# A change to a kernel

A Trainium2 kernel in raw Bass. Each change is traced through the code before it is run; then its result is given, and at the end why.

## The inputs

From the reference program:

~~~python
kernel_name = 'mk_decoder_preln_d2_seqx_r4_f83c89'
~~~

The reference program's inputs, by name, type and shape:

~~~text
x: float32 [16, 256, 256]
ctx_1024: float32 [16, 77, 256]
L0_attn_Wq_w: float32 [256, 256]
L0_attn_Wq_b: float32 [256]
L0_attn_Wk_w: float32 [256, 256]
L0_attn_Wk_b: float32 [256]
L0_attn_Wv_w: float32 [256, 256]
L0_attn_Wv_b: float32 [256]
L0_attn_convq_w: float32 [256, 256, 3]
L0_attn_convq_b: float32 [256]
L0_attn_convk_w: float32 [256, 256, 3]
L0_attn_convk_b: float32 [256]
L0_attn_qproj_w: float32 [256, 512]
L0_attn_qproj_b: float32 [256]
L0_attn_kproj_w: float32 [256, 512]
L0_attn_kproj_b: float32 [256]
L0_attn_tau1_w: float32 [512, 1, 3]
L0_attn_tau1_b: float32 [512]
L0_attn_tau2_w: float32 [16, 512, 1]
L0_attn_tau2_b: float32 [16]
L0_attn_del1_w: float32 [512, 1, 3]
L0_attn_del1_b: float32 [512]
L0_attn_del2_w: float32 [16, 512, 1]
L0_attn_del2_b: float32 [16]
L0_attn_out_w: float32 [256, 256]
L0_attn_out_b: float32 [256]
L0_xattn_Wq: float32 [256, 256]
L0_xattn_bq: float32 [256]
L0_xattn_Wk: float32 [256, 256]
L0_xattn_bk: float32 [256]
L0_xattn_Wv: float32 [256, 256]
L0_xattn_bv: float32 [256]
L0_xattn_Wp: float32 [256, 256]
L0_xattn_bp: float32 [256]
L0_ffn_W_router: float32 [8, 256]
L0_ffn_b_router: float32 [8]
L0_ffn_experts_inter: float32 [8, 256, 1024]
L0_ffn_experts_out: float32 [8, 1024, 256]
L1_attn_Wq: float32 [256, 256]
L1_attn_Wk: float32 [256, 256]
L1_attn_Wv: float32 [256, 256]
L1_attn_Wo: float32 [256, 256]
L1_xattn_w_cq: float32 [256]
L1_xattn_b_cq: float32 []
L1_xattn_w_c: float32 [256]
L1_xattn_b_c: float32 []
L1_xattn_w_q: float32 [256]
L1_xattn_b_q: float32 []
L1_xattn_W_l: float32 [256, 1024]
L1_xattn_b_l: float32 [256]
L1_ffn_gate_query: float32 [16, 256]
L1_ffn_log_temp: float32 []
L1_ffn_w1: float32 [16, 256, 1024]
L1_ffn_b1: float32 [16, 1024]
L1_ffn_w2: float32 [16, 1024, 256]
L1_ffn_b2: float32 [16, 256]
~~~

## The kernel

This version passes the check below. Parts that the changes do not touch are left out, as marked.

~~~python
from contextlib import ExitStack
import numpy as np
import concourse.bass as bass
from concourse import mybir
F32 = mybir.dt.float32
F16 = mybir.dt.float16
U32 = mybir.dt.uint32
ALU = mybir.AluOpType
ACT = mybir.ActivationFunctionType
AX = mybir.AxisListType
P = 128
B, S, D = 16, 256, 256
NT = S // P
TILES = B * NT
KT = D // P
H, DH = 16, 16
HP = H // 2
CTX = 77
TAPS = 3
# ... lines 20 to 45 left out
    def wait(self, n=None):
# ... lines 47 to 62 left out
        self.before, self.now = before, now
# ... lines 64 to 69 left out
def stagger(eng, twins, front, half):
# ... lines 71 to 74 left out
    first, second, last = (Turn(n, n + 1) for n in (0, 1, B // 2 - 1))
    front(twins[0], first)
    both(first, second, None)
    with eng.Fori(1, B // 2 - 1) as i:
        this = Turn(i, eng.snap(i + 1))
        both(this, Turn(this.now, eng.snap(i + 2)), Turn(i - 1, i))
    both(last, None, Turn(last.before - 1, last.before))
# ... lines 82 to 87 stand in the diff
    i = np.arange(P)
    c = {}
    c["ident"] = np.eye(P)
    taps = np.ones((P, 3, P))
    taps[:, 1, 0] = 0
    taps[:, 2, P - 1] = 0
    c["taps"] = taps.reshape(P, -1)
    blk = (i[:, None] // DH == i[None, :] // DH)
# ... lines 96 to 101 stand in the diff
    inv = np.float32(10000.0) ** (-np.arange(half, dtype=np.float32) / np.float32(half))
    pos = np.arange(S, dtype=np.float32)
    ang = (pos[:, None] * inv[None, :]).astype(np.float32)
    for name, f in (("rope_cos", np.cos), ("rope_sin", np.sin)):
        c[name] = f(ang).reshape(NT, P, half).transpose(1, 0, 2).reshape(P, -1)
# ... lines 107 to 124 left out
COL_AT, COL_COLS = columns([
    ("dw", 2 * KT * 2 * TAPS), ("dw_b", 2 * KT * 2), ("q_b", KT), ("k_b", KT), ("cq_b", KT), ("ck_b", KT),
    ("w_cq", KT), ("w_c", KT), ("w_q", KT)])
WA_AT, WA_COLS = columns([
# ... lines 129 to 135 stand in the diff
    with ExitStack() as ctx:
        sig = Signals(nc, ctx)
        raw = ctx.enter_context(nc.sbuf_tensor("fold_raw", [P, WA_COLS], F32))
        mid = ctx.enter_context(nc.sbuf_tensor("fold_mid", [P, 2 * KT * TAPS * D], F32))
        lb = ctx.enter_context(nc.sbuf_tensor("fold_lb", [P, 2 * KT * 3 * P], F32))
        cb = ctx.enter_context(nc.sbuf_tensor("fold_cb", [P, 2 * KT * P], F32))
        banks = mem.banks
        first = WB_AT["x_q"][0]
        def w(name):
            a, z = WA_AT[name]
            return raw[:, a:z]
        mid_v = mid[:, :].rearrange("p (s h k o) -> p s h k o", s=2, h=KT, k=TAPS)
        lb_v = lb[:, :].rearrange("p (s h v t) -> p s h v t", s=2, h=KT, v=3)
# ... lines 149 to 155 stand in the diff
                sp.dma_start(mem.consts[:, :], dram["consts"]).then_inc(sig["small_loaded"], 16)
                sp.dma_start(mem.cols[:, :], dram["cols"]).then_inc(sig["small_loaded"], 16)
                sp.dma_start(mem.bias[:, :], dram["bias"].broadcast_to([P, BIAS_COLS])).then_inc(sig["small_loaded"], 16)
                sp.dma_start(raw[:, WA_COLS // 2:], dram["wa"][:, WA_COLS // 2:]).then_inc(sig["k_loaded"], 16)
                sp.dma_start(mem.x[:, :], dram["x"]).then_inc(sig["x_loaded"], 16)
                sp.dma_start(mem.wb[:, 0:first], dram["wb"][:, 0:first]).then_inc(sig["wb_loaded"], 16)
                sp.dma_start(mem.wb[:, first:], dram["wb"][:, first:]).then_inc(mem.sig["later_weights"], 16)
# ... lines 163 to 166 left out
                sp.wait_ge(sig["wb_loaded"], 16)
            @block.tensor
            def _(pe):
                n = 0
                for s, (side, fold, bias) in enumerate(sides):
                    pe.wait_ge(sig[side + "_loaded"], 16)
# ... lines 173 to 186 left out
                for s, (side, fold, bias) in enumerate(sides):
                    proj = tiles(w(side + "_in"), KT)
                    for k in range(TAPS):
                        for jh in range(KT):
                            if m >= 4:
                                pe.wait_ge(sig["fold_copied"], m - 3)
# ... lines 193 to 196 left out
                            mm.then_inc(sig["fold_made"], 1)
# ... lines 198 to 212 left out
            def _(dve):
# ... lines 214 to 217 left out
                for s, (side, fold, bias) in enumerate(sides):
                    dve.wait_ge(sig[side + "_loaded"], 16)
# ... lines 220 to 231 left out
                for s, side in enumerate("qk"):
                    a = COL_AT[side + "_b"][0]
                    c = COL_AT[f"c{side}_b"][0]
# ... lines 235 to 237 left out
                                                None, ALU.mult)
# ... lines 239 to 249 stand in the diff
                            if m >= FOLDS // 2:
                                for t in range(4):
# ... lines 252 to 257 stand in the diff
                        dve.tensor_tensor(tiles(bias[:, :])[:, t, :], banks[4 + 2 * s + t][:, 0:D],
                                          mem.row("a_" + side), ALU.add)
            @block.gpsimd
            def _(pool):
# ... lines 262 to 268 left out
                for p in range(2):
                    qs, ks = (t[p][:, :].rearrange("p (a c) -> p a c", c=STACK) for t in (mem.q_stack, mem.k_stack))
                    va = mem.v_aug[p][:, :].rearrange("p (a c) -> p a c", c=32)
# ... lines 272 to 278 stand in the diff
    with ExitStack() as ctx:
        sig = Signals(nc, ctx)
# ... lines 281 to 302 left out
            def _(act):
                act.wait_ge(sig["var_ready"], 1)
                act.activation(std, b, ACT.Sqrt).then_inc(sig["std_ready"], 1)
# ... lines 306 to 332 left out
def transpose_stack(pe, mem, out, stack, t):
    v = stack[:, :].rearrange("p (t c s) -> p t c s", t=NT, s=2 * STACK)
    o = out.bitcast(F16)
    for c in range(HP):
        ins = pe.transpose(o[:, c * P:(c + 1) * P], v[:, t, c, :], mem.ident16[:, :])
    return ins
# ... lines 339 to 346 stand in the diff
            return a.rearrange("p (h d) -> p h d", d=DH)
        def fp16_bank(bank):
            return bank.bitcast(F16).rearrange("p (c t) -> p c t", c=HP)
        probs = [ctx.enter_context(nc.sbuf_tensor(f"a_probs{i}", [P, 4 * S], F32)) for i in range(4)]
        twins = []
        for p in range(2):
            def sb(name, cols, dt=F32):
                return ctx.enter_context(nc.sbuf_tensor(f"a_{name}{p}", [P, cols], dt))
# ... lines 355 to 359 left out
            u.xn = sb("xn", W2)
# ... lines 361 to 363 left out
            u.td = sb("td", NT * 2 * H)
            u.nm = sb("nm", NT * H)
            u.q_t, u.k_t = sb("q_t", HP * S, F16), sb("k_t", HP * S, F16)
# ... lines 367 to 372 stand in the diff
            u.qt_v, u.kt_v = (t[:, :].rearrange("p (c t) -> p c t", t=S) for t in (u.q_t, u.k_t))
# ... lines 374 to 376 left out
            u.o_bank = [u.high, u.low]
# ... lines 378 to 380 left out
        with nc.Block() as block:
            @block.tensor
            def _(pe):
                def turn_x(u, i):
                    pe.wait_ge(u["xn_ready"], i.now)
# ... lines 386 to 418 stand in the diff
                    pe.wait_ge(u["q_stack_ready"], now)
                    transpose_stack(pe, mem, u.high, u.q_stack, 0).then_inc(u["q_t_made0"], 1)
                    transpose_stack(pe, mem, u.ring_bank[0], u.q_stack, 1).then_inc(u["q_t_made1"], 1)
                    pe.wait_ge(u["k_stack_ready"], now)
                    transpose_stack(pe, mem, u.ring_bank[1], u.k_stack, 0).then_inc(u["k_t_made0"], 1)
                    transpose_stack(pe, mem, u.low, u.k_stack, 1).then_inc(u["k_t_made1"], 1)
                def rows(u, i, s):
# ... lines 426 to 430 left out
                    for p in range(2):
                        if s:
                            pe.wait_ge(u["max_taken"], i.count(16, 2 * s - 1 + p))
                        part = slice(STACK * p, STACK * (p + 1))
# ... lines 435 to 439 left out
                def turn_again(u, i):
                    pe.wait_ge(u["neg_max_ready"], i.now)
                    transpose_stack(pe, mem, u.high, u.q_stack, 0).then_inc(u["q_again_made0"], 1)
                    transpose_stack(pe, mem, u.low, u.q_stack, 1).then_inc(u["q_again_made1"], 1)
                def columns_of_scores(u, i, w, j, c):
# ... lines 445 to 452 left out
                    for p in range(2):
                        if c >= 2:
                            pe.wait_ge(u["exp_done"], i.count(16, 2 * c - 3 + p))
                        part = slice(STACK * p, STACK * (p + 1))
# ... lines 457 to 461 left out
                def weigh(u, i, g):
                    bk = u.o_bank[g % 2]
# ... lines 464 to 466 left out
                    for kt in range(NT):
                        for r in range(4):
                            c, p = 2 * g + r // 2, r % 2
                            mm = pe.matmul(bk[32 * r:32 * r + 32, 0:S], u.v_v[:, kt, 4 * g + r, :],
                                           probs[c % 4][:, (p * NT + kt) * S:(p * NT + kt + 1) * S],
                                           start=kt == 0, stop=kt == NT - 1, tile_position=(0, 32 * r),
                                           skip_group_check=True)
# ... lines 474 to 483 left out
                def turn_o(u, i):
                    pe.wait_ge(u["on_ready"], i.now)
                    transpose_entry(pe, mem, u.low, u.on[:, :]).then_inc(u["on_transposed"], 1)
# ... lines 487 to 493 left out
                def front(w, j):
                    turn_x(w, j)
                    project_v(w, j)
                    for side in range(2):
# ... lines 498 to 505 stand in the diff
                        turn_x(w, j)
# ... lines 507 to 511 left out
                            project_qk(w, j, n // 4, n // 2 % 2, n % 2)
                    if w:
# ... lines 514 to 524 stand in the diff
                            weigh(u, i, c // 2 - 1)
                    weigh(u, i, 3)
# ... lines 527 to 531 left out
                stagger(pe, twins, front, half)
            @block.scalar
# ... lines 534 to 545 stand in the diff
                                             scale=mem.cols[:, dwc + TAPS * c:dwc + TAPS * c + 1])
                    ins.then_inc(u["first_tap"], 1)
# ... lines 548 to 553 stand in the diff
                def high_queries(u, i):
                    act.wait_ge(u["qs_ready"], i.now)
                    act.wait_ge(u["q_again_made1"], i.before)
                    act.activation(u.qst[:, :, 0:2 * DH].rearrange("p a (r d) -> p a r d", r=2),
                                   heads(u.qs[:, :]).unsqueeze(2).to_broadcast([P, NT * H, 2, DH]), ACT.Copy
# ... lines 559 to 564 left out
                def copy_again(u, i):
                    act.wait_ge(u["q_again_made0"], i.now)
                    act.activation(u.qt_v[:, :, 0:P], fp16_bank(u.high), ACT.Copy).then_inc(u["q_again_ready0"], 1)
# ... lines 568 to 577 left out
                def copy_o(u, i):
                    act.wait_ge(u["on_transposed"], i.now)
                    act.activation(u.on_t[:, :], u.low, ACT.Copy).then_inc(u["on_t_copied"], 1)
                def front(w, j):
# ... lines 582 to 587 stand in the diff
                def half(u, i, w, j, w_before):
                    if w:
                        pad_x(w, j)
# ... lines 591 to 596 stand in the diff
                        exp_td(w, j)
                    exponentials(u, i, 2)
# ... lines 599 to 609 left out
            def _(pool):
                def high_keys(u, i):
                    pool.wait_ge(u["k_ready"], i.now)
                    pool.wait_ge(u["k_t_made1"], i.before)
                    settle(pool, sig)
                    for r in (0, 2 * DH):
                        ins = pool.tensor_copy(u.kst[:, :, r:r + DH], heads(u.kf[:, :]))
                    ins.then_inc(u["k_hi"], 1)
                with pool.Fori(0, B // 2) as i:
                    this = Turn(i, pool.snap(i + 1))
                    for u in twins:
                        high_keys(u, this)
# ... lines 622 to 629 stand in the diff
                        dve.wait_ge(u["first_tap"], i.now)
                    k = 1 + part // 2
                    for c in range(4 * (part % 2), 4 * (part % 2) + 4):
                        w = dwc + TAPS * c + k
                        ins = dve.scalar_tensor_tensor(out=u.dw_v[:, c, :], in0=u.xp[:, (c // 2) % 2, k:k + S],
# ... lines 635 to 641 left out
                def take_v(u, i):
                    dve.wait_ge(u["v_made"], i.now)
# ... lines 644 to 648 left out
                def take_qk(u, i):
                    dve.wait_ge(u["k_made"], i.now)
                    dve.wait_ge(u["on_transposed"], i.before)
                    dve.tensor_tensor(u.kf[:, :], u.ring_bank[1], mem.bias_k[:, :], ALU.add).then_inc(u["k_ready"], 1)
                    dve.wait_ge(u["q_made"], i.now)
                    dve.tensor_tensor(u.qf[:, :], u.ring_bank[0], mem.bias_q[:, :], ALU.add).then_inc(u["q_ready"], 1)
                def take_td(u, i):
                    dve.wait_ge(u["td_made"], i.now)
# ... lines 657 to 675 left out
                def stack_keys(u, i):
# ... lines 677 to 682 left out
                    dve.tensor_tensor(kd[:, :, :, C_DELTA + 1], deltas, kd[:, :, :, C_DELTA],
                                      ALU.subtract).then_inc(u["k_stack_ready"], 1)
                def stack_queries(u, i):
                    dve.wait_ge(u["q_hi"], i.now)
                    dve.memset(u.qst[:, :, C_MAX:C_MAX + 2], 0.0)
                    dve.tensor_tensor(u.qst[:, :, 2 * DH:3 * DH], heads(u.qs[:, :]), u.qst[:, :, 0:DH],
                                      ALU.subtract).then_inc(u["q_stack_ready"], 1)
# ... lines 690 to 701 left out
                def stack_maxima(u, i):
# ... lines 703 to 705 left out
                    dve.tensor_tensor(u.qst[:, :, C_MAX + 1], u.nm[:, :], u.qst[:, :, C_MAX],
                                      ALU.subtract).then_inc(u["neg_max_ready"], 1)
                def copy_again(u, i):
                    dve.wait_ge(u["q_again_made1"], i.now)
                    dve.tensor_copy(u.qt_v[:, :, P:2 * P], fp16_bank(u.low)).then_inc(u["q_again_ready1"], 1)
# ... lines 711 to 713 left out
                def update(u, i):
                    residual_add(dve, sig, mem, i.before * 2 + u.p, i.now, u["out_made"], u.high,
                                 mem.row("a_out"), order, u.tmp[:, :]).then_inc(u["x_updated"], 1)
# ... lines 717 to 722 stand in the diff
                    take_qk(w, j)
# ... lines 724 to 728 left out
                    order.restart()
# ... lines 730 to 735 stand in the diff
                    copy_again(u, i)
# ... lines 737 to 760 left out
def divide_by_sums(dve, u, now, order, o_bank, rec, on, floor=None):
# ... lines 762 to 775 left out
def cross_attention(nc, mem, dram):
    with ExitStack() as ctx:
        sig = Signals(nc, ctx)
        NX = P + 8
        w_q, w_kv, w_o = (tiles(mem.w(n), KT) for n in ("x_q", "x_kv", "x_out"))
# ... lines 781 to 783 left out
        for p in range(2):
            def sb(name, cols, dt=F32):
                return ctx.enter_context(nc.sbuf_tensor(f"b_{name}{p}", [P, cols], dt))
            u = Twin(sig, p)
            u.bank = mem.banks[4 * p:4 * p + 4]
            u.xn, u.q = sb("xn", W2), sb("q", W2)
# ... lines 790 to 797 left out
        with nc.Block() as block:
            @block.sync
            def _(sp):
                with sp.Fori(0, B // 2) as i:
                    for u in twins:
                        sp.wait_ge(u["kv_projected"], i)
                        sp.dma_start(u.c_t[:, :], dram["ctx_t"][bass.ds((i * 2 + u.p) * P, P), :]
                                     ).then_inc(u["ctx_loaded"], 16)
            @block.tensor
            def _(pe):
                pe.wait_ge(mem.sig["later_weights"], 16)
                with pe.Fori(0, B // 2) as i:
# ... lines 810 to 817 left out
                    for u in twins:
                        pe.wait_ge(u["xn_ready"], now)
                        pe.wait_ge(u["o_t_ready"], i)
                        transpose_entry(pe, mem, u.bank[1], u.xn[:, :]).then_inc(u["xn_transposed"], 1)
# ... lines 822 to 957 left out
def routed_experts(nc, mem, dram):
    xs, ys = dram["slots_in"], dram["slots_out"]
    with ExitStack() as ctx:
        def sb(name, cols, dt=F32, c=ctx):
            return c.enter_context(nc.sbuf_tensor("c_" + name, [P, cols], dt))
# ... lines 963 to 973 left out
def router_logits(nc, mem, xnorm, logits):
    with ExitStack() as ctx:
        sig = Signals(nc, ctx)
        xn, xn_t = ([ctx.enter_context(nc.sbuf_tensor(f"c_{n}{p}", [P, W2], F32)) for p in range(2)]
                    for n in ("xn", "xn_t"))
        bank, w_r, xt_v = mem.banks, tiles(mem.w("router"), KT), [tiles(t[:, :], KT) for t in xn_t]
# ... lines 980 to 998 left out
            def _(act):
                with act.Fori(0, B // 2) as i:
                    now = act.snap(i + 1)
                    for p in range(2):
                        act.wait_ge(sig[f"xn_transposed{p}"], now)
                        act.wait_ge(sig[f"logits_made{p}"], i)
                        act.activation(xn_t[p][:, :], bank[p], ACT.Copy).then_inc(sig[f"xn_t_ready{p}"], 1)
            @block.gpsimd
            def _(pool):
                with pool.Fori(0, B // 2) as i:
                    now = pool.snap(i + 1)
                    for p in range(2):
                        pool.wait_ge(sig[f"xn_ready{p}"], now)
                        settle(pool, sig)
                        pool.tensor_copy(xnorm[:, bass.ds((i * 2 + p) * W2, W2)], xn[p][:, :]
                                         ).then_inc(sig[f"xn_kept{p}"], 1)
# ... lines 1015 to 1032 left out
def choose_experts(nc, mem, logits, idx, gidx, wgt):
    with ExitStack() as ctx:
        sig = Signals(nc, ctx)
        NE = TILES * E0
        def sb(name, cols):
            return ctx.enter_context(nc.sbuf_tensor("c_" + name, [P, cols], F32))
# ... lines 1039 to 1044 left out
        bank = mem.banks
# ... lines 1046 to 1052 left out
        with nc.Block() as block:
            @block.scalar
            def _(act):
                act.wait_ge(sig["shifted"], 1)
                act.activation(w[:, :], w[:, :], ACT.Exp).then_inc(sig["exp_done"], 1)
            @block.tensor
            def _(pe):
                pe.wait_ge(sig["chosen_ready"], 1)
                pe.matmul(bank[0][:, 0:NE], mem.const("before"), chosen[:, :], start=True, stop=True)
                pe.matmul(bank[1][:, 0:NE], mem.const("taps")[:, 0:P], chosen[:, :], start=True,
                          stop=True).then_inc(sig["counted"], 1)
            @block.vector
            def _(dve):
# ... lines 1066 to 1070 left out
                dve.tensor_tensor(v(w), v(logits), wide(red), ALU.subtract).then_inc(sig["shifted"], 1)
# ... lines 1072 to 1113 left out
def scatter_rows(nc, mem, dram, xnorm, idx):
    with ExitStack() as ctx:
        sig = Signals(nc, ctx)
        with nc.Block() as block:
            @block.gpsimd
            def _(pool):
                n = 0
                pool.wait_ge(mem.sig["slots_cleared"], 16)
                for k in range(2):
                    for t in range(TILES):
                        pool.indirect_dma_start(dram["slots_in"], bass.IndirectOffsetOnAxis(ap=idx[k][:, t:t + 1], axis=0),
# ... lines 1125 to 1134 stand in the diff
            step(p, Turn(eng.snap(i * 2 + p), eng.snap(i * 2 + p + 1)), 2)
    for p in range(2):
        step(p, Turn(count - 2 + p, count - 1 + p), 1 - p)
def expert_blocks(nc, mem, dram):
# ... lines 1139 to 1141 left out
    with ExitStack() as ctx:
        sig = Signals(nc, ctx)
        def sb(name, cols, dt=F32):
            return ctx.enter_context(nc.sbuf_tensor("c_" + name, [P, cols], dt))
        raw1, raw2, xg = sb("raw1", KT * F0), sb("raw2", IT * D), sb("xg", CT * D)
        w1 = [sb("w1" + s, KT * F0, F16) for s in ("hi", "lo")]
        w2 = [[sb(f"w2{s}{p}", IT * D, F16) for s in ("hi", "lo")] for p in range(2)]
# ... lines 1149 to 1152 left out
        bank = mem.banks
# ... lines 1154 to 1156 left out
        with nc.Block() as block:
            @block.sync
            def _(sp):
                def load(p, e, more):
                    sp.wait_ge(sig["turned"], e.count(4, 0))
                    sp.dma_start(tiles(xg[:, :], CT), dram["slots_in"][bass.ds(e.before * CAP0, CAP0), :]
                                 .rearrange("(c p) d -> p c d", p=P)).then_inc(sig["x_loaded"], 16)
                    sp.wait_ge(sig["w1_split"], e.before)
                    sp.dma_start(raw1[:, :], dram["e0_w1"][bass.ds(e.before * P, P), :]).then_inc(sig["w1_loaded"], 16)
                    sp.wait_ge(sig["w2_split"], e.before)
                    sp.dma_start(raw2[:, :], dram["e0_w2"][bass.ds(e.before * P, P), :]).then_inc(sig["w2_loaded"], 16)
                each_expert(sp, E0, load)
# ... lines 1169 to 1206 left out
            def _(act):
                act.preload_act_table(ACT.Relu)
                def split_w1(e):
                    act.wait_ge(sig["w1_loaded"], e.count(16, 16))
                    act.activation(w1[0][:, :], raw1[:, :], ACT.Copy).then_inc(sig["w1_hi"], 1)
                def split_w2(p, e):
                    act.wait_ge(sig["w2_loaded"], e.count(16, 16))
                    act.activation(w2[p][0][:, :], raw2[:, :], ACT.Copy).then_inc(sig["w2_hi"], 1)
# ... lines 1215 to 1276 left out
            def _(pool):
                def store(p, e, more):
                    pool.wait_ge(sig["y_stored"], e.count(16, 0))
                    pool.sem_inc(sig["y_free"], 1)
                    pool.wait_ge(sig["y_read"], e.count(CT, CT))
                    settle(pool, sig)
                    pool.dma_start(dram["slots_out"][bass.ds(e.before * CAP0, CAP0), :].rearrange("(c p) d -> p c d", p=P),
                                   tiles(y[p][:, :], CT)).then_inc(sig["y_stored"], 16)
                each_expert(pool, E0, store)
                pool.wait_ge(sig["y_stored"], 16 * E0)
# ... lines 1287 to 1289 left out
        sig = Signals(nc, ctx)
# ... lines 1291 to 1293 left out
            def _(pool):
                for t in range(TILES):
                    if t >= BUFS:
                        pool.wait_ge(sig["added"], t - BUFS + 1)
                    for k in range(2):
                        pool.indirect_dma_start(g[k][t % BUFS][:, :], None, dram["slots_out"],
                                                bass.IndirectOffsetOnAxis(ap=gidx[k][:, t:t + 1], axis=0)
                                                ).then_inc(sig[f"got{t % BUFS}"], 16)
# ... lines 1302 to 1316 left out
def linear_attention(nc, mem):
    with ExitStack() as ctx:
        sig = Signals(nc, ctx)
        QK = 2 * D
        w_qkv, w_o = (tiles(mem.w(n), KT) for n in ("c_qkv", "c_out"))
# ... lines 1322 to 1327 left out
        for p in range(2):
            def sb(name, cols, dt=F32):
                return ctx.enter_context(nc.sbuf_tensor(f"d_{name}{p}", [P, cols], dt))
# ... lines 1331 to 1335 left out
            u.xn, u.xn_t = sb("xn", W2), sb("xn_t", KT * S)
# ... lines 1337 to 1351 left out
        with nc.Block() as block:
            @block.tensor
            def _(pe):
# ... lines 1355 to 1393 left out
                def multiply(u, i, s):
# ... lines 1395 to 1399 left out
                    for p in range(2):
                        if s:
                            pe.wait_ge(u["masked"], i.count(8, 2 * s - 1 + p))
                        part = slice(STACK * p, STACK * (p + 1))
# ... lines 1404 to 1408 left out
                def weigh(u, i, s):
                    t, f = divmod(s, 2)
                    pe.wait_ge(u["masked"], i.count(8, 2 * s + 2))
                    for g in (2 * f, 2 * f + 1):
# ... lines 1413 to 1416 left out
                        for r in range(4):
                            hd = 4 * g + r
                            c, p = (hd % 8) // 2, hd % 2
                            mm = pe.matmul(out[32 * r:32 * r + 32, :], u.v_v[:, t, hd, :],
                                           prods[s][:, (p * 4 + c) * P:(p * 4 + c + 1) * P], start=t == 0, stop=True,
                                           tile_position=(0, 32 * r), skip_group_check=True)
# ... lines 1423 to 1448 left out
                def half(u, i, w, j, w_before):
# ... lines 1450 to 1474 left out
            def _(act):
# ... lines 1476 to 1513 left out
                def half(u, i, w, j, w_before):
# ... lines 1515 to 1543 left out
            def _(dve):
# ... lines 1545 to 1619 left out
                def half(u, i, w, j, w_before):
# ... lines 1621 to 1643 left out
def coattention(nc, mem, dram):
    with ExitStack() as ctx:
        sig = Signals(nc, ctx)
# ... lines 1647 to 1651 left out
        for p in range(2):
            def sb(name, cols, dt=F32):
                return ctx.enter_context(nc.sbuf_tensor(f"e_{name}{p}", [P, cols], dt))
            u = Twin(sig, p)
            u.bank = mem.banks[4 * p:4 * p + 4]
            u.xn, u.xn_t, u.c_t, u.c_n = sb("xn", W2), sb("xn_t", KT * S), sb("c_t", KT * CTX), sb("c_n", D)
# ... lines 1658 to 1673 left out
            def _(sp):
                with sp.Fori(0, B // 2) as i:
                    for u in twins:
                        b = i * 2 + u.p
                        sp.wait_ge(u["similar"], i)
                        sp.dma_start(u.c_t[:, :], dram["ctx_t"][bass.ds(b * P, P), :]).then_inc(u["ctx_t_loaded"], 16)
                        sp.wait_ge(u["c2q_made"], i)
                        sp.dma_start(u.c_n[0:CTX, :], dram["ctx"][bass.ds(b * CTX, CTX), :]
                                     ).then_inc(u["ctx_loaded"], 16)
# ... lines 1683 to 1842 left out
GROUPS, EB = 2, B // 2
def sinkhorn_experts(nc, mem, dram, out):
    with ExitStack() as ctx:
        def sb(name, cols, dt=F32, c=ctx):
            return c.enter_context(nc.sbuf_tensor("f_" + name, [P, cols], dt))
# ... lines 1848 to 1856 left out
def gate_logits(nc, mem, dram, out, logits):
    with ExitStack() as ctx:
        sig = Signals(nc, ctx)
        xn = [ctx.enter_context(nc.sbuf_tensor(f"f_xn{p}", [P, W2], F32)) for p in range(2)]
        xn_t = [ctx.enter_context(nc.sbuf_tensor(f"f_xn_t{p}", [P, KT * S], F32)) for p in range(2)]
        inv_temp = ctx.enter_context(nc.sbuf_tensor("f_inv_temp", [P, 1], F32))
        bank, w_g, xt_v = mem.banks, tiles(mem.w("gate"), KT), [tiles(t[:, :], KT) for t in xn_t]
# ... lines 1864 to 1866 left out
            def _(sp):
                sp.dma_start(out.rearrange("(t p) d -> p t d", p=P),
                             tiles(mem.x[:, :], TILES)).then_inc(sig["x_stored"], 16)
                with sp.Fori(0, B // 2) as i:
                    for p in range(2):
                        sp.wait_ge(sig[f"xn_ready{p}"], sp.snap(i + 1))
                        sp.dma_start(dram["tokens"][bass.ds((i * 2 + p) * S, S), :].rearrange("(t p) d -> p t d", p=P),
                                     tiles(xn[p][:, :])).then_inc(sig[f"xn_stored{p}"], 16)
                for p in range(2):
                    sp.wait_ge(sig[f"xn_stored{p}"], 16 * (B // 2))
                sp.wait_ge(sig["x_stored"], 16)
# ... lines 1878 to 1894 left out
            def _(act):
                act.activation(inv_temp[:, :], mem.row("log_temp"), ACT.Exp).then_inc(sig["temp_ready"], 1)
                with act.Fori(0, B // 2) as i:
                    now = act.snap(i + 1)
                    for p in range(2):
                        act.wait_ge(sig[f"xn_transposed{p}"], now)
                        act.wait_ge(sig[f"logits_made{p}"], i)
                        act.activation(xn_t[p][:, :], bank[p], ACT.Copy).then_inc(sig[f"xn_t_ready{p}"], 1)
# ... lines 1903 to 1921 left out
def sinkhorn(nc, mem, logits, affinity):
    STEPS, COLS, N = 6, GROUPS * S, B * NT
    with ExitStack() as ctx:
        sig = Signals(nc, ctx)
        def sb(name, cols):
            return ctx.enter_context(nc.sbuf_tensor("f_" + name, [P, cols], F32))
# ... lines 1928 to 1935 left out
        with nc.Block() as block:
            @block.tensor
            def _(pe):
                with pe.Fori(0, STEPS) as i:
                    now = pe.snap(i + 1)
                    pe.wait_ge(sig["t_tok_ready"], now)
                    for c in range(COLS // P):
                        mm = pe.transpose(by_expert[:, c * P:(c + 1) * P], t_tok[:, c * P:(c + 1) * P], mem.const("ident"))
                    mm.then_inc(sig["by_expert_ready"], 1)
                    pe.wait_ge(sig["t_exp_ready"], now)
                    for c in range(COLS // P):
                        mm = pe.transpose(by_token[:, c * P:(c + 1) * P], t_exp[:, c * P:(c + 1) * P], mem.const("ident"))
                    mm.then_inc(sig["by_token_ready"], 1)
            @block.scalar
            def _(act):
                act.preload_act_table_set("natural_log_exp_and_others")
                with act.Fori(0, STEPS) as i:
# ... lines 1953 to 1959 left out
                    for g in range(GROUPS):
                        ins = act.activation(w[:, g * S:(g + 1) * S], by_expert[:, g * S:(g + 1) * S], ACT.Exp,
                                             bias=neg_top[:, g:g + 1])
# ... lines 1963 to 2001 left out
def choose_tokens(nc, mem, affinity, rows, gates):
    with ExitStack() as ctx:
        sig = Signals(nc, ctx)
        def sb(name, cols, dt=F32):
            return ctx.enter_context(nc.sbuf_tensor("f_" + name, [P, cols], dt))
        best, where = sb("best", GROUPS * CAP1), sb("where", GROUPS * CAP1, U32)
        token, left = sb("token", GROUPS * CAP1), sb("left", GROUPS * S)
        bank = mem.banks
        with nc.Block() as block:
            @block.tensor
            def _(pe):
                pe.wait_ge(sig["best_ready"], 1)
                pe.transpose(bank[1][:, 0:P], best[:, :], mem.const("ident")).then_inc(sig["gates_made"], 1)
                pe.wait_ge(sig["token_ready"], 1)
                pe.transpose(bank[2][:, 0:P], token[:, :], mem.const("ident")).then_inc(sig["rows_made"], 1)
            @block.vector
            def _(dve):
# ... lines 2019 to 2038 left out
                for g in range(GROUPS):
                    half = slice(g * CAP1, (g + 1) * CAP1)
# ... lines 2041 to 2046 left out
def gated_experts(nc, mem, dram, out, rows, gates):
# ... lines 2048 to 2050 left out
    with ExitStack() as ctx:
        sig = Signals(nc, ctx)
        def sb(name, cols, dt=F32):
            return ctx.enter_context(nc.sbuf_tensor("f_" + name, [P, cols], dt))
        raw1, raw2 = sb("raw1", KT * F1), sb("raw2", IT * D)
        w1 = [sb("w1" + s, KT * F1, F16) for s in ("hi", "lo")]
        w2 = [[sb(f"w2{s}{p}", IT * D, F16) for s in ("hi", "lo")] for p in range(2)]
# ... lines 2058 to 2064 left out
        bank = mem.banks
# ... lines 2066 to 2068 left out
        with nc.Block() as block:
            @block.sync
            def _(sp):
                def load(p, e, more):
                    sp.wait_ge(sig["w1_free"], e.before)
                    sp.dma_start(raw1[:, :], dram["e1_w1"][bass.ds(e.before * P, P), :]).then_inc(sig["w1_loaded"], 16)
                    sp.dma_start(b1[p][:, :], dram["e1_b1"][bass.ds(e.before * P, P), :]).then_inc(sig["w1_loaded"], 16)
                    sp.wait_ge(sig["w2_free"], e.before)
                    sp.dma_start(raw2[:, :], dram["e1_w2"][bass.ds(e.before * P, P), :]).then_inc(sig["w2_loaded"], 16)
                    sp.dma_start(b2[p][:, :], dram["e1_b2"][bass.ds(e.before, 1), :].broadcast_to([P, D])
                                 ).then_inc(sig["w2_loaded"], 16)
                each_expert(sp, E1, load)
# ... lines 2081 to 2119 left out
            def _(act):
# ... lines 2121 to 2131 left out
                def expert(p, e, more):
                    act.wait_ge(sig["y_made"], e.count(CT, 0))
                    act.wait_ge(sig["w1_loaded"], e.count(32, 32))
                    for n in range(NH):
                        it, c = divmod(n, 2)
                        src, bias = bank[2 * c + it % 2], b1[p][:, it:it + 1]
# ... lines 2138 to 2147 left out
            def _(dve):
                def prepare(p, e):
# ... lines 2150 to 2156 left out
                    dve.tensor_tensor(w1[1][:, :], raw1[:, :], w1[0][:, :], ALU.subtract).then_inc(sig["w1_free"], 1)
# ... lines 2158 to 2229 left out
class Memory:
    def __init__(self, nc, ctx):
        def sb(name, cols, dt=F32):
            return ctx.enter_context(nc.sbuf_tensor(name, [P, cols], dt))
# ... lines 2234 to 2238 left out
        self.bias = sb("bias", BIAS_COLS)
# ... lines 2240 to 2242 left out
        self.sig = Signals(nc, ctx)
        lower = [ctx.enter_context(nc.psum_tensor(f"bank{i}", [P, 512], F32)) for i in range(4)]
        self.rings = [ctx.enter_context(nc.psum_tensor(f"ring{i}", [P, 1024], F32)) for i in range(2)]
        self.banks = [t[:, :] for t in lower] + [r[:, i * 512:(i + 1) * 512] for r in self.rings for i in range(2)]
# ... lines 2247 to 2253 stand in the diff
        def sb(name, cols, dt=F32):
            return ctx.enter_context(nc.sbuf_tensor(name, [P, cols], dt))
        self.q_stack = [sb(f"q_stack{p}", NT * H * STACK, F16) for p in range(2)]
        self.k_stack = [sb(f"k_stack{p}", NT * H * STACK, F16) for p in range(2)]
        self.v_aug = [sb(f"v_aug{p}", NT * H * 32) for p in range(2)]
    def const(self, name):
        a, z = CONST_AT[name]
        return self.consts[:, a:z]
# ... lines 2262 to 2264 left out
    def w(self, name):
        a, z = WB_AT[name]
        return self.wb[:, a:z]
def store_residual(nc, mem, out):
    with ExitStack() as ctx:
        sig = Signals(nc, ctx)
        with nc.Block() as block:
            @block.sync
            def _(sp):
                sp.dma_start(out.rearrange("(t p) d -> p t d", p=P),
                             tiles(mem.x[:, :], TILES)).then_inc(sig["x_stored"], 16)
                sp.wait_ge(sig["x_stored"], 16)
def decoder(nc, dram, out, only=None):
    with ExitStack() as ctx:
        mem = Memory(nc, ctx)
# ... lines 2280 to 2303 left out
        if only in (None, 4):
# ... lines 2305 to 2307 left out
        if only in (None, 5):
# ... lines 2309 to 2319 left out
def lay_out(i):
    wa, wb = {}, {}
    for s in "qk":
        conv = i[f"L0_attn_conv{s}_w"]
        proj = i[f"L0_attn_{s}proj_w"]
        wa[s + "_conv"] = halves(conv.transpose(0, 2, 1).reshape(D, TAPS * D))
# ... lines 2326 to 2328 left out
    t2 = [i[f"L0_attn_{n}2_w"][:, :, 0].T.reshape(KT, P, 2, H).transpose(1, 0, 2, 3).reshape(P, -1)
# ... lines 2330 to 2335 stand in the diff
    wb["x_out"] = halves(i["L0_xattn_Wp"].T)
    wb["router"] = halves(i["L0_ffn_W_router"].T)
    wb["c_qkv"] = halves(np.concatenate([i[f"L1_attn_W{s}"].T for s in "qkv"], 1))
# ... lines 2339 to 2382 left out
~~~

## The check

Each version is built for the chip and then run in the instruction-level simulator with its race detector on. The run must end, and the outputs must be finite and agree with the reference within bounds. A version can fail by a data race, a semaphore race, a deadlock, NaN or inf, wrong values, a read of memory that it has not written, or a refusal by the build. The simulator fills memory that was never written with NaN and refuses most reads of bytes that still belong to an earlier tile.

## Change 1, to the kernel above

~~~diff
--- before.py
+++ after.py
@@ -82,6 +82,10 @@
     half(twins[1], last, None, None, last)
 def value(eng, v):
     return v if isinstance(v, int) else eng.snap(v)
+def split_product(pe, out, left, right, first, last):
+    for n, (a, b) in enumerate(((0, 0), (0, 1), (1, 0))):
+        mm = pe.matmul(out, left[a], right[b], start=first and n == 0, stop=last and n == 2)
+    return mm
 def tiles(t, n=NT):
     return t.rearrange("p (n w) -> p n w", n=n)
 def const_table():
@@ -96,6 +100,7 @@
     heads = (i[:, None] // DH == np.arange(8)[None, :])
     c["head_block"] = np.concatenate([blk, heads], 1)
     c["head_block32"] = np.repeat(heads, 32, 1)
+    c["quarters"] = (i[:, None] % 32 == np.arange(H)[None, :])
     c["before"] = (i[:, None] < i[None, :])
     c["causal4"] = np.tile(i[:, None] <= i[None, :], (1, 4))
     half = DH // 2
@@ -129,7 +134,7 @@
     ("q_conv", KT * TAPS * D), ("q_tail", KT * D), ("q_head", KT * D), ("q_in", KT * D),
     ("k_conv", KT * TAPS * D), ("k_tail", KT * D), ("k_head", KT * D), ("k_in", KT * D)])
 WB_AT, WB_COLS = columns([
-    ("a_v", KT * D), ("a_out", KT * D), ("a_td", 2 * 4 * H),
+    ("a_v", KT * D), ("a_out", KT * D), ("a_td", 2 * 4 * 32),
     ("x_q", KT * D), ("x_kv", KT * 2 * D), ("x_out", KT * D), ("router", KT * E0),
     ("c_qkv", KT * 3 * D), ("c_out", KT * D), ("l", 4 * KT * D), ("gate", KT * E1)])
 def attention_weights(nc, mem, dram):
@@ -149,7 +154,21 @@
         cb_v = cb[:, :].rearrange("p (s h t) -> p s h t", s=2, h=KT)
         taps = mem.const("taps").rearrange("p (v t) -> p v t", v=3)
         sides = (("q", mem.fold_q, mem.bias_q), ("k", mem.fold_k, mem.bias_k))
+        def part(fold, half, tap):
+            return fold[:, (half * TAPS + tap) * D:(half * TAPS + tap + 1) * D]
         with nc.Block() as block:
+            @block.scalar
+            def _(act):
+                m = 0
+                for s, (side, fold, bias) in enumerate(sides):
+                    for k in range(TAPS):
+                        for jh in range(KT):
+                            act.wait_ge(sig["fold_made"], m + 1)
+                            act.activation(part(fold[0], jh, k), banks[m % 4][:, 0:D], ACT.Copy
+                                           ).then_inc(sig["fold_high"], 1)
+                            m += 1
+                act.wait_ge(sig["wb_loaded"], 16)
+                act.activation(mem.w_v[0][:, :], mem.w("a_v"), ACT.Copy).then_inc(sig["w_v_high"], 1)
             @block.sync
             def _(sp):
                 sp.dma_start(raw[:, 0:WA_COLS // 2], dram["wa"][:, 0:WA_COLS // 2]).then_inc(sig["q_loaded"], 16)
@@ -239,11 +258,12 @@
                 ins.then_inc(sig["lb_made"], 1)
                 m = 0
                 for s, (side, fold, bias) in enumerate(sides):
-                    fold_v = fold[:, :].rearrange("p (h k o) -> p h k o", h=KT, k=TAPS)
                     for k in range(TAPS):
                         for jh in range(KT):
-                            dve.wait_ge(sig["fold_made"], m + 1)
-                            dve.tensor_copy(fold_v[:, jh, k, :], banks[m % 4][:, 0:D]).then_inc(sig["fold_copied"], 1)
+                            high, low = (part(f, jh, k) for f in fold)
+                            dve.wait_ge(sig["fold_high"], m + 1)
+                            dve.tensor_tensor(low, banks[m % 4][:, 0:D], high, ALU.subtract
+                                              ).then_inc(sig["fold_copied"], 1)
                             m += 1
                             if m == FOLDS // 2:
                                 dve.wait_ge(sig["x_loaded"], 16)
@@ -252,6 +272,8 @@
                                     statistics(4 * (m - FOLDS // 2) + t)
                 for t in range(4 * (FOLDS // 2 + 1), TILES):
                     statistics(t)
+                dve.wait_ge(sig["w_v_high"], 1)
+                dve.tensor_tensor(mem.w_v[1][:, :], mem.w("a_v"), mem.w_v[0][:, :], ALU.subtract)
                 for s, (side, fold, bias) in enumerate(sides):
                     for t in range(NT):
                         dve.wait_ge(sig["bias_made"], 2 * s + t + 1)
@@ -272,7 +294,8 @@
                     pool.memset(ks[:, :, C_MAX:C_MAX + 2], 1.0)
                     pool.memset(qs[:, :, C_DELTA:C_DELTA + 2], 1.0)
                     pool.memset(va[:, :, DH:DH + 1], 1.0)
-                    pool.memset(mem.x_pad[p][:, :], 0.0)
+                    for t in (mem.x_pad[p], *mem.x_parts[p]):
+                        pool.memset(t[:, :], 0.0)
 STACK = 64
 C_MAX, C_DELTA = 3 * DH, 3 * DH + 2
 def norm_scales(nc, mem, name):
@@ -339,8 +362,9 @@
 def first_attention(nc, mem):
     with ExitStack() as ctx:
         sig = Signals(nc, ctx)
-        fold_q, fold_k = (t[:, :].rearrange("p (h k o) -> p h k o", h=KT, k=TAPS) for t in (mem.fold_q, mem.fold_k))
-        w_v, w_o = (tiles(mem.w(n), KT) for n in ("a_v", "a_out"))
+        folds = [[t[:, :].rearrange("p (h k o) -> p h k o", h=KT, k=TAPS) for t in parts]
+                 for parts in (mem.fold_q, mem.fold_k)]
+        w_v, w_o = [tiles(t[:, :], KT) for t in mem.w_v], tiles(mem.w("a_out"), KT)
         w_td = mem.w("a_td").rearrange("p (s c h) -> p s c h", s=2, c=4)
         dwc, dwb = COL_AT["dw"][0], COL_AT["dw_b"][0]
         def heads(a):
@@ -367,6 +391,8 @@
             u.o_t = sb("o_t", 4 * S)
             u.rec = sb("rec", NT * H)
             u.xp = tiles(mem.x_pad[p][:, :], KT)
+            u.x_parts = [tiles(t[:, :], KT) for t in mem.x_parts[p]]
+            u.td_parts = u.xn
             u.dw_v = u.dw[:, :].rearrange("p (c t) -> p c t", t=S)
             u.qst, u.kst = (t[:, :].rearrange("p (a c) -> p a c", c=STACK) for t in (u.q_stack, u.k_stack))
             u.v_v = mem.v_aug[p][:, :].rearrange("p (t h c) -> p t h c", t=NT, c=32)
@@ -386,33 +412,42 @@
                     pe.wait_ge(u["on_t_copied"], i.before)
                     transpose_entry(pe, mem, u.low, u.xn[:, :]).then_inc(u["xn_transposed"], 1)
                 def project_v(u, i):
-                    pe.wait_ge(u["x_pad_ready"], i.now)
+                    pe.wait_ge(u["x_parts_ready"], i.now)
                     pe.wait_ge(u["x_updated"], i.before)
                     for t in range(NT):
                         for h in range(KT):
-                            mm = pe.matmul(u.high[:, t * D:(t + 1) * D], u.xp[:, h, 1 + t * P:1 + (t + 1) * P],
-                                           w_v[:, h, :], start=h == 0, stop=h == KT - 1)
+                            mm = split_product(pe, u.high[:, t * D:(t + 1) * D],
+                                               [x[:, h, 1 + t * P:1 + (t + 1) * P] for x in u.x_parts],
+                                               [w[:, h, :] for w in w_v], h == 0, h == KT - 1)
                     mm.then_inc(u["v_made"], 1)
                 def project_qk(u, i, side, t, part):
                     if side == 0 and t == 0 and part == 0:
-                        pe.wait_ge(u["x_pad_ready"], i.now)
+                        pe.wait_ge(u["x_parts_ready"], i.now)
                         pe.wait_ge(u["on_ready"], i.before)
-                    fold, bk = (fold_q, fold_k)[side], u.ring_bank[side]
+                    bk = u.ring_bank[side]
                     for n in range(3 * part, 3 * part + 3):
                         k, h = divmod(n, KT)
-                        mm = pe.matmul(bk[:, t * D:(t + 1) * D], u.xp[:, h, k + t * P:k + (t + 1) * P],
-                                       fold[:, h, k, :], start=n == 0, stop=n == TAPS * KT - 1)
+                        mm = split_product(pe, bk[:, t * D:(t + 1) * D],
+                                           [x[:, h, k + t * P:k + (t + 1) * P] for x in u.x_parts],
+                                           [f[:, h, k, :] for f in folds[side]], n == 0, n == TAPS * KT - 1)
                     if t == NT - 1 and part == 1:
                         mm.then_inc(u[("q_made", "k_made")[side]], 1)
-                def tau_delta(u, i, t):
+                def tau_delta(u, i):
                     pe.wait_ge(u["gelu_ready"], i.now)
                     for s in range(2):
                         for c in range(4):
+                            mm = pe.matmul(u.low[32 * c:32 * c + 32, s * S:(s + 1) * S], w_td[:, s, c, :],
+                                           u.dw_v[:, s * 4 + c, :], start=True, stop=True,
+                                           tile_position=(0, 32 * c), skip_group_check=True)
+                    mm.then_inc(u["td_parts_made"], 1)
+                def sum_tau_delta(u, i):
+                    pe.wait_ge(u["td_parts_ready"], i.now)
+                    for t in range(NT):
+                        for s in range(2):
                             mm = pe.matmul(u.low[:, (t * 2 + s) * H:(t * 2 + s + 1) * H],
-                                           u.dw_v[:, s * 4 + c, t * P:(t + 1) * P], w_td[:, s, c, :],
-                                           start=c == 0, stop=c == 3)
-                    if t == NT - 1:
-                        mm.then_inc(u["td_made"], 1)
+                                           u.td_parts[:, s * S + t * P:s * S + (t + 1) * P], mem.const("quarters"),
+                                           start=True, stop=True)
+                    mm.then_inc(u["td_made"], 1)
                 def turn_stacks(u, i):
                     now = i.now
                     pe.wait_ge(u["v_ready"], now)
@@ -498,8 +533,8 @@
                         for t in range(NT):
                             for part in range(2):
                                 project_qk(w, j, side, t, part)
-                    for t in range(NT):
-                        tau_delta(w, j, t)
+                    tau_delta(w, j)
+                    sum_tau_delta(w, j)
                     turn_stacks(w, j)
                 def half(u, i, w, j, w_before):
                     if w:
@@ -514,11 +549,11 @@
                         project_qk(w, j, 1, 1, 1)
                     turn_again(u, i)
                     if w:
-                        tau_delta(w, j, 0)
+                        tau_delta(w, j)
                     for c in range(HP):
                         columns_of_scores(u, i, w, j, c)
-                        if w and c == 0:
-                            tau_delta(w, j, 1)
+                        if w and c == 1:
+                            sum_tau_delta(w, j)
                         if w and c == 2:
                             project_v(w, j)
                         if c >= 3 and c % 2:
@@ -534,12 +569,13 @@
             def _(act):
                 def pad_x(u, i):
                     act.wait_ge(u["xn_transposed"], i.now)
-                    act.wait_ge(u["k_made"], i.before)
+                    act.wait_ge(u["v_made"], i.before)
                     act.wait_ge(u["conv_done"], i.before)
+                    act.activation(u.x_parts[0][:, :, 1:S + 1], tiles(u.low, KT), ACT.Copy).then_inc(u["x_high"], 1)
                     act.activation(u.xp[:, :, 1:S + 1], tiles(u.low, KT), ACT.Copy).then_inc(u["x_pad_ready"], 1)
                 def first_tap(u, i):
                     act.wait_ge(u["x_pad_ready"], i.now)
-                    act.wait_ge(u["td_made"], i.before)
+                    act.wait_ge(u["td_parts_made"], i.before)
                     for c in range(8):
                         ins = act.activation(u.dw_v[:, c, :], u.xp[:, (c // 2) % 2, 0:S], ACT.Identity,
                                              bias=mem.cols[:, dwb + c:dwb + c + 1],
@@ -548,6 +584,9 @@
                 def gelu(u, i):
                     act.wait_ge(u["conv_done"], i.now)
                     act.activation(u.dw[:, :], u.dw[:, :], ACT.Gelu).then_inc(u["gelu_ready"], 1)
+                def copy_td_parts(u, i):
+                    act.wait_ge(u["td_parts_made"], i.now)
+                    act.activation(u.td_parts[:, :], u.low, ACT.Copy).then_inc(u["td_parts_ready"], 1)
                 def exp_td(u, i):
                     act.wait_ge(u["td_logits"], i.now)
                     act.activation(u.td[:, :], u.td[:, :], ACT.Exp, scale=-1.0).then_inc(u["td_exp"], 1)
@@ -582,6 +621,7 @@
                     pad_x(w, j)
                     first_tap(w, j)
                     gelu(w, j)
+                    copy_td_parts(w, j)
                     exp_td(w, j)
                     high_queries(w, j)
                     copy_queries(w, j)
@@ -591,6 +631,8 @@
                         first_tap(w, j)
                         gelu(w, j)
                     copy_again(u, i)
+                    if w:
+                        copy_td_parts(w, j)
                     exponentials(u, i, 0)
                     exponentials(u, i, 1)
                     if w:
@@ -622,8 +664,13 @@
             @block.vector
             def _(dve):
                 order = Order(dve, sig["dve_step"])
+                def low_x(u, i):
+                    dve.wait_ge(u["x_high"], i.now)
+                    dve.wait_ge(u["v_made"], i.before)
+                    dve.tensor_tensor(u.x_parts[1][:, :, 1:S + 1], tiles(u.low, KT), u.x_parts[0][:, :, 1:S + 1],
+                                      ALU.subtract).then_inc(u["x_parts_ready"], 1)
                 def norm(u, i):
-                    dve.wait_ge(u["xn_transposed"], i.before)
+                    dve.wait_ge(u["td_made"], i.before)
                     normalize(dve, mem, i.before * 2 + u.p, u.xn[:, :]).then_inc(u["xn_ready"], 1)
                 def convolve(u, i, part):
                     if part == 0:
@@ -717,6 +764,7 @@
                 def front(w, j):
                     norm(w, j)
                     norm(twins[1], j)
+                    low_x(w, j)
                     for part in range(4):
                         convolve(w, j, part)
                     take_v(w, j)
@@ -730,6 +778,8 @@
                 def half(u, i, w, j, w_before):
                     for s in range(8):
                         maximum(u, i, s)
+                        if w and s == 0:
+                            low_x(w, j)
                         if w and 2 <= s < 6:
                             convolve(w, j, s - 2)
                     stack_maxima(u, i)
@@ -1125,10 +1175,6 @@
                                                 xnorm[:, t * D:(t + 1) * D], None).then_inc(sig["scattered"], 16)
                         n += 1
                 pool.wait_ge(sig["scattered"], 16 * n)
-def split_product(pe, out, left, right, first, last):
-    for n, (a, b) in enumerate(((0, 0), (0, 1), (1, 0))):
-        mm = pe.matmul(out, left[a], right[b], start=first and n == 0, stop=last and n == 2)
-    return mm
 def each_expert(eng, count, step):
     with eng.Fori(0, count // 2 - 1) as i:
         for p in range(2):
@@ -2247,7 +2293,9 @@
     def attention(self, nc, ctx):
         def sb(name, cols, dt=F32):
             return ctx.enter_context(nc.sbuf_tensor(name, [P, cols], dt))
-        self.fold_q, self.fold_k = sb("fold_q", KT * TAPS * D), sb("fold_k", KT * TAPS * D)
+        self.fold_q, self.fold_k = ([sb(f"fold_{s}{part}", KT * TAPS * D, F16) for part in ("hi", "lo")] for s in "qk")
+        self.w_v = [sb("w_v" + part, KT * D, F16) for part in ("hi", "lo")]
+        self.x_parts = [[sb(f"x_{part}{p}", KT * (S + 2), F16) for part in ("hi", "lo")] for p in range(2)]
         self.bias_q, self.bias_k = sb("bias_q", W2), sb("bias_k", W2)
         self.x_pad = [sb(f"x_pad{p}", KT * (S + 2)) for p in range(2)]
     def stacks(self, nc, ctx):
@@ -2330,6 +2378,7 @@
           for n in ("tau", "del")]
     wb["a_v"] = halves(i["L0_attn_Wv_w"].T)
     wb["a_out"] = halves(i["L0_attn_out_w"].T)
+    t2 = [np.pad(w.reshape(P, 4, H), ((0, 0), (0, 0), (0, 32 - H))).reshape(P, -1) for w in t2]
     wb["a_td"] = np.concatenate(t2, 1)
     wb["x_q"] = halves(i["L0_xattn_Wq"].T)
     wb["x_kv"] = halves(np.concatenate([i["L0_xattn_Wk"].T, i["L0_xattn_Wv"].T], 1))
~~~

### Trace

1. Hunks in order.
- `split_product` moves up; it issues three matmuls per call.
- The const table gains `quarters` [128,16].
- `a_td` grows from 2*4*16 to 2*4*32 columns.
- The weight block gains a scalar program: `fold_high`, `w_v_high`, banks 0-3, `mem.w_v[0]`.
- DVE fold copies become subtractions into the low halves; the low half of `w_v` is added.
- Pool clears `x_parts` as well.
- `folds` and `w_v` become lists of F16 parts; `u.td_parts = u.xn`.
- PE: `project_v` and `project_qk` use `x_parts`; `tau_delta` writes all of `u.low`; `sum_tau_delta` is new, called at c == 1.
- ACT: `pad_x` writes two tensors; `copy_td_parts` is new; some waits change.
- DVE: `low_x` is new; `norm` waits on `td_made`.
- Memory: F16 pairs. `lay_out`: padding of `t2`.

2. Fold preparation. PE fills bank m%4 and raises `fold_made`. ACT waits for m+1, writes the high half and raises `fold_high`. DVE waits `fold_high` m+1, reads the same bank and raises `fold_copied`. For m=4 PE waits `fold_copied` 1, so bank 0 has been read by both engines. ACT is then on another bank, since its next read is bank (m+1)%4. `part(fold, half, tap)` starts at (half*3+tap)*256, which matches the view `(h k o)`. For half 1, tap 2 it covers 1280:1536, the end of the tensor.

3. `w_v`. `a_v` lies in `wb[:, 0:first]`; ACT waits `wb_loaded` 16, and DVE waits `w_v_high`, which follows it. F32 minus F16 into F16 is the operand form of the existing `w1[1]` split. Deadlock? ACT's last wait needs only a DMA that SP issues unconditionally in the printed lines. Closed.

4. Tau/delta shapes. `t2` reshaped to (128,4,16) and padded to 32 gives 128 columns; two of them give 256 = 2*4*32. `w_td[:, s, c, :]` is [128,32] and `dw_v[:, s*4+c, :]` is [128,256], so the output is [32,256] at partitions 32c, with `tile_position=(0, 32 * c)`, the form used in `weigh`. With s=1, `start=True` clears the written bits of that quadrant of the bank, but s=0 is complete and its data stays; the Trainium skill (PSUM page) says only bits are cleared. After eight matmuls all 128 partitions × 512 columns are written, so the whole-bank copy reads no unwritten byte.

5. The sum: `td_parts[:, s*256+t*128 : +128]` transposed times `quarters` adds rows 32c+h over c for h<16. Rows 16-31 meet zeros in `quarters` and hold zeros from the padding. Output columns (t*2+s)*16 are the former ones, so `take_td` finds its layout.

6. Life of `xn`. DVE `normalize` writes it, PE `turn_x` reads it, ACT overwrites it after `td_parts_made`, which PE raises behind `turn_x`; matmuls complete in order. PE reads it again and raises `td_made`; the next `norm` waits `td_made` at `i.before`. For turn 0 that is 0, for turn 1 it is 1. Could this wait deadlock? The printed DVE `half` up to `copy_again(u, i)` contains no `norm`. By then PE has passed `turn_again`, and `tau_delta(w, j)` needs only `gelu_ready`, whose `conv_done` comes from s=2..5, earlier on DVE. The placement of the steady `norm` is left out.

7. ACT/PE cycle at c == 1. `sum_tau_delta` waits `td_parts_ready`. ACT does `copy_again`, then `copy_td_parts`, then exponentials. PE does `turn_again`, `tau_delta`, then scores c=0 and c=1; the `exp_done` wait begins at c >= 2. Thus ACT's copy needs nothing behind the PE wait. `exp_td` comes after `exponentials(u, i, 1)`, whose columns PE has already issued by then. Closed.

8. `low_x` position. In `half`, DVE takes `maximum(u, i, 0)` first, then waits `x_high`. PE has `turn_x(w, j)` at the head, and the waiting `project_qk` part 0 sits in the loop with the rows; the lines just before it are left out. The trailing `project_qk(w, j, 1, 1, 1)` is part 7, so parts 0-6 fit rows 1-7, which puts part 0 behind row 0. `maximum(0)` then does not need `x_parts_ready`. ACT `pad_x` waits for `xn_transposed`, `v_made` and `conv_done` of the past only. In `front`, `low_x` follows both norms, whose turn-0 waits are zero.

9. Reuse of `x_parts`. `pad_x` waits `v_made` at `i.before`. In `front`, V is projected before Q and K, so `v_made` 1 precedes the Q/K reads: is there a hazard for turn 1? `pad_x` also waits `xn_transposed` 2, and that transpose stands on PE behind every projection of turn 0. The reads are therefore over. DVE waits `x_high`, which inherits this. `x_parts_ready` covers both halves, because DVE had waited for ACT's high half. `xp` is no longer read by PE; its DVE reader is covered by `conv_done`, and so is its ACT reader, since DVE waits `first_tap` before it raises `conv_done`.

10. Life of `u.low`. The transpose is read by ACT twice and DVE once. `tau_delta` overwrites it after `gelu_ready`; gelu follows both ACT reads, and waits `conv_done`, which DVE raises after `low_x`. `copy_td_parts` reads it before `sum_tau_delta` writes, through `td_parts_ready`. All write/read pairs are ordered. `dw` is protected by `td_parts_made` before the next `first_tap`.

11. Two readers together? `pad_x` raises `x_high` after its first activation, then reads `u.low` again for `xp`. Of ACT's signals `low_x` waits only `x_high`, so DVE and ACT may read one bank and the same quadrants at once. The Trainium skill (PSUM page) says reads against reads also raise `PSUM_COLLISION` on silicon. No printed line orders the two reads. No byte differs by order, so as a memory race there is none; whether the check's detector counts two reads as a bank conflict is not settled by the code. This stays open.

12. Groups in `split_product`: start only at n=0 of the first piece, stop at n=2 of the last. Halves t=0 and t=1 of a bank are finished one after the other, so clearing bits harms no open group. The dropped low*low term is about 2^-22 relative. `x_parts` columns 0 and S+1 keep the Pool zeros: writes cover 1:257 of 258.

13. Space. Folds keep their bytes: two F16 of 1536 replace one F32. Growth is 2048 B (`w_v`), 4128 B (`x_parts`), 512 B (`a_td`) and 64 B (`quarters`), 6752 B per partition. Widths of several tensors are left out, so the total cannot be formed; some risk remains.

14. Weighing. Layout, semaphores and write orders close. The riskiest access is `low_x` on `u.low`: its write hazard is closed by `act.wait_ge(u["conv_done"], i.now)` in `gelu`, but its overlap with the second ACT read is a bank conflict if reads are counted. That, and then space, are the possible failures; a pass is the likelier forecast.

Verdict before the run: it passes the check (chance of passing: 64 in 100).

### Result

The version failed with a data race.

~~~text
PsumBankConflict: PSUM bank conflict (core 0): DVE READ(bank0) and the earlier Activation READ(bank0) both use PSUM bank 0, partitions 0-31, and nothing orders them: the earlier instruction is Activation instruction #16 and engine DVE is only synchronized with Activation instructions through #15.
Prior Instruction I-2340 : ACT Activation out=[dt.float32@x_pad0_set+1:[[516, 128], [258, 2], [1, 256]]] in=[dt.float32@bank0_set:[[512, 128], [1, 512]], 0, 1, 0] func=ActivationFunctionType.Copy  update:S[x_pad_ready_0_109]++1
Current Instruction I-2900 : DVE TensorTensor wait:S[v_made_0_26]>=0 out=[dt.float16@x_lo0_set+1:[[516, 128], [258, 2], [1, 256]]] in=[dt.float32@bank0_set:[[512, 128], [1, 512]], dt.float16@x_hi0_set+1:[[516, 128], [258, 2], [1, 256]]] op=AluOpType.subtract  update:S[x_parts_ready_0_24]++1
~~~

## Trying a fix

Step 11 found this fault. In the message I-2340 is the second activation of `pad_x`, Activation #16, and I-2900 is `low_x` on DVE, ordered only through #15, which raises `x_high`. `low_x` must also wait for `x_pad_ready`, which #16 raises.

~~~diff
--- before.py
+++ after.py
@@ -667,4 +667,5 @@
                 def low_x(u, i):
                     dve.wait_ge(u["x_high"], i.now)
+                    dve.wait_ge(u["x_pad_ready"], i.now)
                     dve.wait_ge(u["v_made"], i.before)
                     dve.tensor_tensor(u.x_parts[1][:, :, 1:S + 1], tiles(u.low, KT), u.x_parts[0][:, :, 1:S + 1],
~~~

Both ACT reads of `u.low` then end before DVE reads it, in `front` and in `half`. ACT raises `x_pad_ready` directly after `x_high` with no wait between, so no deadlock is added. The next increment of `x_pad_ready` waits for `conv_done`, which DVE raises after `low_x`. Space does not change. The run stopped in the first use of `low_x`, so a later fault may still be hidden, for example around the left-out `norm` placement. Chance of passing: 84 in 100.

The patched version passed the check.

The run confirms that one more wait in `low_x` satisfies the whole check, and no fault behind the first one showed; the patched version was not run on a chip. The patch cures the fault: both ACT reads of `u.low` end before the DVE read. It gives up their overlap and leaves the `x_high` wait redundant, since ACT raises `x_pad_ready` later. Swapping the two activations, so that the second one raises `x_high`, would likely serve too; that was not run.

## Why change 1 failed

Two engines may not use one PSUM bank and quadrant at once, reads against reads included. The rule comes from the Trainium skill's PSUM page, and the check applies it. Before the change, `pad_x` held the single read of the transposed x in `u.low`, and DVE took that data from `u.xp`, so nothing could meet it. On a chip, overlapping reads end with status 1004 and mostly return wrong data, by the same page; this kernel's overlap on a chip is not run.

The trace in hindsight. Step 11 found the exact pair and then did not count it as a fault: "No byte differs by order, so as a memory race there is none", and "This stays open". It assumed that two reads might be harmless to the check, although the page it cited says that colliding reads return wrong data. The check's list of failures does not name a PSUM bank conflict, but the result reports one as a data race. The order was missing in the code itself and needed no luck in timing. Step 14 then ranked it as merely possible and forecast a pass, against its own finding.

Step 10 listed the two ACT reads and one DVE read of `u.low` but ordered only writes against reads. The space risk of step 13 was not borne out: its sum of 6752 B recounts correctly, this version was built and simulated, and the patched version adds no tensor. Steps 6 to 8, on deadlock, hold as far as the passing run shows.

To carry over. When a change gives a PSUM bank a reader on a second engine, check that each access by the first engine to the same bank and quadrant, reads included, is ordered either before or after the new read; a signal raised between two reads of the bank orders only the first.
